# A change to a kernel

A Trainium2 kernel in raw Bass. Each change is traced through the code before it is run; then its result is given, and at the end why.

## The inputs

The reference program's inputs, by name, type and shape:

~~~text
L0_attn_x: float32 [4, 512, 256]
L0_attn_W_q: float32 [256, 256]
L0_attn_W_k: float32 [256, 256]
L0_attn_W_v: float32 [256, 256]
L0_attn_W_o: float32 [256, 256]
L0_ffn_Wr: float32 [256, 12]
L0_ffn_br: float32 [12]
L0_ffn_w1: float32 [12, 256, 640]
L0_ffn_b1: float32 [12, 640]
L0_ffn_w2: float32 [12, 640, 256]
L0_ffn_b2: float32 [12, 256]
L0_ffn_Wp1: float32 [256, 128]
L0_ffn_bp1: float32 [128]
L0_ffn_Wp2: float32 [128, 1]
L0_ffn_bp2: float32 [1]
L1_attn_kv_k: float32 [32, 128, 256]
L1_attn_kv_v: float32 [32, 128, 256]
L1_attn_Wq: float32 [256, 256]
L1_attn_Wo: float32 [256, 256]
L1_ffn_gate_w: float32 [8, 256]
L1_ffn_w_gate: float32 [8, 256, 176]
L1_ffn_w_up: float32 [8, 256, 176]
L1_ffn_w_down: float32 [8, 176, 256]
L1_ffn_shgate_w: float32 [256]
L1_ffn_shw_gate: float32 [256, 352]
L1_ffn_shw_up: float32 [256, 352]
L1_ffn_shw_down: float32 [352, 256]
~~~

## The kernel

This version passes the check below. Parts that the changes do not touch are left out, as marked.

~~~python
from contextlib import ExitStack
import concourse.bass as bass
from concourse import mybir
F32 = mybir.dt.float32
F32R = mybir.dt.float32r
BF16 = mybir.dt.bfloat16
F16 = mybir.dt.float16
U32 = mybir.dt.uint32
I32 = mybir.dt.int32
ACT = mybir.ActivationFunctionType
ALU = mybir.AluOpType
X = mybir.AxisListType.X
P = 128
D = 256
KD = D // P
NB = 4
S = 512
NT = NB * S // P
TB = S // P
# ... lines 20 to 24 left out
HEADS, DH = 16, 16
KEYS = 4096
NKT = KEYS // P
HG = 4
NG = HEADS // HG
PARTS = 3
QP = 2
SIDE = 3
HALF = 64
ROWS = SIDE * DH + QP
Q_PART = [0, 0, 1]
K_PART = [0, 1, 0]
NP = HG // 2
VC = DH + 1
# ... lines 39 to 44 left out
def build(nc, a, out):
    with ExitStack() as ctx:
        arrivals = ctx.enter_context(ExitStack())
        def sb(name, shape, dt=F32, stack=ctx, side=None):
            return stack.enter_context(nc.sbuf_tensor(name, shape, dt, side=side))
        def sem(name):
            return ctx.enter_context(nc.semaphore(name))
        ps = ctx.enter_context(nc.psum_tensor("banks", [P, 8, 512], F32))
        kparts = nc.dram_tensor("key_parts", [QP, D, KEYS], F32, kind="Internal").ap()
        qparts = nc.dram_tensor("query_parts", [QP, D, NB * S], F32, kind="Internal").ap()
        normed = nc.dram_tensor("normed_rows", [NB * S, D], F32, kind="Internal").ap()
        placed = nc.dram_tensor("expert_rows", [TOP0 * NB * S + NBLK * P, D], F32, kind="Internal").ap()
# ... lines 57 to 101 left out
        def f32(t):
            return t.bitcast(F32)
# ... lines 104 to 120 left out
        def norm_apply(dve, n, rows, L):
# ... lines 122 to 124 left out
            for t in range(TB):
                nc.vector.tensor_scalar(L.xn[:, t, :], rows(t), L.meanvar[:, t, 0:1], L.rstd[:, t:t + 1],
                                        ALU.subtract, ALU.mult).then_inc(L.norm_done, 1)
# ... lines 128 to 130 left out
        def norm_pool(pool, n, L):
            pool.wait_ge(L.var_done, n + 1)
            nc.gpsimd.tensor_tensor(L.rstd[:], L.vareps[:], mhalf[:], ALU.pow).then_inc(L.rstd_done, 1)
# ... lines 134 to 146 left out
        main = Lane("", 0, xn, xnT, ctx)
# ... lines 148 to 154 left out
        def choose_start(ch, nt, ne, z_ready):
# ... lines 156 to 159 left out
            nc.vector.tensor_tensor(z[:, 0:nt, 0:ne], z[:, 0:nt, 0:ne], spread(zmax, nt, ne), ALU.subtract).then_inc(z_ready, 1)
# ... lines 161 to 180 left out
        with ExitStack() as l0:
# ... lines 182 to 250 left out
            with ExitStack() as at:
                scale = float(D) ** -0.5
                class AttnLane(Lane):
                    def __init__(self, c):
# ... lines 255 to 263 left out
                        (self.q_mm, self.k_mm, self.v_mm, self.score_mm, self.pT_mm, self.pv_mm, self.proj_mm, self.route_mm,
                         self.q_taken, self.k_taken, self.v_taken, self.nmax_done, self.p_done, self.pT_act, self.pT_dve,
                         self.o_taken, self.rrec_done, self.x_done, self.rows_out) = self.attn_sems = sems(" ".join(n + tag for n in (
                             "q_mm k_mm v_mm score_mm pT_mm pv_mm proj_mm route_mm q_taken k_taken v_taken nmax_done "
                             "p_done pT_act pT_dve o_taken rrec_done x_done rows_out").split()))
                lanes = [AttnLane(c) for c in range(2)]
                assert NB % 2 == 0
                with nc.Fori(0, NB // 2) as b2i:
                    def rows_of(c):
                        return lambda t: x[:, bass.ds(2 * TB * b2i + TB * c + t, 1), :].rearrange("p o d -> p (o d)")
                    with nc.Block() as block:
                        @block.sync
                        def _(sp):
# ... lines 277 to 280 left out
                            for c, L in enumerate(lanes):
                                sp.wait_ge(L.norm_done, 2 * TB)
                                sp.dma_start(normed.rearrange("(t p) d -> p t d", p=P)[:, bass.ds(2 * TB * b2i + TB * c, TB), :],
                                             L.xn[:]).then_inc(L.rows_out, 16)
                            for L in lanes:
                                sp.wait_ge(L.rows_out, 16)
                        @block.gpsimd
                        def _(pool):
                            for L in lanes:
                                norm_pool(pool, 0, L)
                            for L in lanes:
                                norm_pool(pool, 1, L)
                        @block.tensor
                        def _(pe):
                            def project(L, w, bank, done):
                                for m in range(KD):
# ... lines 297 to 299 left out
                                    mm.then_inc(done, 1)
# ... lines 301 to 315 left out
                            def scores(L):
                                pe.wait_ge(L.k_taken, KD)
                                for i in range(TB):
                                    if i >= 2:
                                        pe.wait_ge(L.v_taken, i - 1)
                                    for m in range(KD):
                                        mm = nc.tensor.matmul(ps[:, L.bank + i, :], L.qT[:, m, i * P:(i + 1) * P], L.kT[:, m, :],
                                                              start=(m == 0), stop=(m == KD - 1))
                                    mm.then_inc(L.score_mm, 1)
# ... lines 325 to 361 left out
                            scores(one)
                            scores(two)
# ... lines 364 to 440 left out
            with ExitStack() as ex:
# ... lines 442 to 477 left out
                ksp = [se(f"ksp{i}", [P, QP, KD, KC], F32R) for i in range(2)]
# ... lines 479 to 508 left out
                def owners_of(engine, nb):
                    _, values = nc.values_load_multi_w_load_instructions(
                        owner_i[0:1, nb:min(nb + LOADED, NBLK)], engines=[engine], min_val=0, max_val=E0 - 1,
                        skip_runtime_bounds_check_because="a count from 0 that the vector engine has clamped to the last expert")
                    return list(values)
                LOADED = 4
                with nc.Block() as block:
                    @block.sync
                    def _(sp):
                        cols = lambda n: slice(n * KC, (n + 1) * KC)
                        sp.wait_ge(owners_ready, 1)
                        for b in range(NBLK):
# ... lines 521 to 534 left out
                            if b in KEY_STORE:
                                n = KEY_STORE[b]
                                sp.wait_ge(key_parts, n + 1)
                                if n >= 1:
                                    sp.wait_ge(keys_out, 16 * QP * n)
                                for s in range(QP):
                                    sp.dma_start(kparts[s].rearrange("(k p) c -> p k c", p=P)[:, :, cols(n)],
                                                 f32(ksp[n % 2][:, s])).then_inc(keys_out, 16)
                        sp.wait_ge(keys_out, 16 * QP * NKC)
# ... lines 544 to 653 left out
                    def _(act):
# ... lines 655 to 659 left out
                        for b in range(NBLK):
# ... lines 661 to 670 left out
                            if b in KEY_SPLIT:
                                n = KEY_SPLIT[b]
                                act.wait_ge(keys_in, 16 * (n + 1))
                                if n >= 2:
                                    act.wait_ge(keys_out, 16 * QP * (n - 1))
# ... lines 676 to 685 left out
                    def _(dve):
# ... lines 687 to 695 left out
                        tt(dtop[:], top[:, :, 0:TOP0], top[:, :, 0:1].to_broadcast([P, NT, TOP0]), ALU.subtract).then_inc(z_ready, 1)
# ... lines 697 to 704 left out
                        ch(tt(tiles_base[:], tiles_run[:], tiles_sum[:], ALU.subtract))
# ... lines 706 to 710 left out
                        ch(tt(first_block[:], last_block[:], nblocks[:], ALU.subtract))
# ... lines 712 to 797 left out
                        for b in range(NBLK):
# ... lines 799 to 805 left out
                            if b in KEY_SPLIT:
                                n = KEY_SPLIT[b]
                                dve.wait_ge(keys_high, n + 1)
                                tt(ksp[n % 2][:, 1], kf[n % 2][:], f32(ksp[n % 2][:, 0]), ALU.subtract).then_inc(key_parts, 1)
# ... lines 810 to 823 left out
        gate_in, rows1_out = sems("gate_in rows1_out")
# ... lines 825 to 833 left out
        def store_rows(sp, b, n):
            sp.wait_ge(main.norm_done, TB * (n + b + 1))
            sp.dma_start(normed.rearrange("(t p) d -> p t d", p=P)[:, TB * b:TB * (b + 1), :], xn[:]).then_inc(rows1_out, 16)
        with ExitStack() as l1:
            l1_used = []
            def l1_sems(names):
                made = [l1.enter_context(nc.semaphore(n)) for n in names.split()]
                l1_used.extend(made)
                return made
            kst = [sb(f"kst{i}", [P, NP, KEYS], F32R, l1) for i in range(2)]
            qst = [sb(f"qst{i}", [P, NP, S], F32R, l1) for i in range(NB)]
            vcur = [sb(f"vcur{i}", [P, NKT, HG, VC], F32, l1) for i in range(2)]
            pring = sb("pring", [P, 2 * HG, S], F32, l1)
            osb = sb("osb", [P, S], F32, l1)
            bc = sb("bc", [P, S], F32, l1)
            sums = sb("sums", [P, HG * S // P], F32, l1)
            recs = nc.dram_tensor("reciprocals", [HG, S], F32).ap()
# ... lines 851 to 859 stand in the diff
            rows_out, rows_in, max_done, high_done, low_done, rows_ready = l1_sems(
                "rows_out rows_in max_done high_done low_done rows_ready")
            q_mm, q_taken, q_split, q_left, q_stored, x_done = l1_sems("q_mm q_taken q_split q_left q_stored x_done")
            def load_ones(sp, i, done):
                for r in range(2):
# ... lines 865 to 870 stand in the diff
                        src = kparts[K_PART[s]].rearrange("(q a r) c -> a r q c", a=2, r=DH)[r, :, g * NP:(g + 1) * NP, :]
                        sp.dma_start(f32(kst[i][r * HALF + s * DH:r * HALF + (s + 1) * DH, :, cols]), src[:, :, cols]).then_inc(done, 16)
            def load_values(sp, g, h):
                c = (g * HG + h) * DH
                sp.dma_start(vcur[g % 2][:, :, h, 0:DH], a["v"].rearrange("(t p) d -> p t d", p=P)[:, :, c:c + DH]
                             ).then_inc(v_loaded[g % 2], 16)
            ZC = 64
            zeros = sb("zeros", [QP, ZC], F32, l1)
            zeros_set, = l1_sems("zeros_set")
            Q_DMAS = 2 * (SIDE + 1)
            def load_queries(sp, i, g):
                for r in range(2):
                    for s in range(SIDE):
                        src = qparts[Q_PART[s]].rearrange("(q a r) c -> a r q c", a=2, r=DH)[r, :, g * NP:(g + 1) * NP,
                                                                                            i * S:(i + 1) * S]
                        sp.dma_start(f32(qst[i][r * HALF + s * DH:r * HALF + (s + 1) * DH]), src).then_inc(q_loaded[i], 16)
                    row = r * HALF + SIDE * DH
                    sp.dma_start(f32(qst[i][row:row + QP]).rearrange("o h s -> o (h s)").rearrange("o (n c) -> o n c", c=ZC),
# ... lines 889 to 902 stand in the diff
                for r in range(2):
                    rows = slice(r * HALF, r * HALF + ROWS)
                    mm = nc.tensor.matmul(ps[:, base + r, :], qst[i][rows, hp, qt * P:(qt + 1) * P],
                                          keys[rows, hp, kb * 512:(kb + 1) * 512], start=True, stop=True)
                return mm
            def max_reduce(u, B, base):
                qt, kb, hp = u // 16, (u % 16) // 2, u % 2
                return nc.vector.tensor_reduce(maxp[:, :, hp, qt, kb], ps[:, base:base + 2, :], X, ALU.max)
            steps = [0]
            def max_total(B):
# ... lines 913 to 927 stand in the diff
                def half_queries(m):
                    for k in range(KD):
                        mm = nc.tensor.matmul(ps[:, 2 + m, :], wqt[:, k, m * P:(m + 1) * P], xnT[:, k, :],
                                              start=(k == 0), stop=(k == KD - 1))
                    mm.then_inc(q_mm, 1)
                def take_queries(act, b):
                    for m in range(KD):
                        act.wait_ge(q_mm, KD * b + m + 1)
                        if m == 0:
                            act.wait_ge(q_stored, 16 * KD * b)
                        nc.scalar.copy(qsp[:, 0, m], ps[:, 2 + m, :]).then_inc(q_split, 1)
                        if b >= 2:
                            act.wait_ge(q_left, KD * (b - 1) + m + 1)
                        nc.scalar.copy(qf[:, m, :], ps[:, 2 + m, :]).then_inc(q_taken, 1)
                def leave(eng, ops, b, m):
                    eng.wait_ge(q_split, KD * b + m + 1)
                    eng.wait_ge(q_taken, KD * (b - 1) + m + 1)
                    ops.tensor_tensor(qsp[:, 1, m], qf[:, m], f32(qsp[:, 0, m]), ALU.subtract).then_inc(q_left, 1)
# ... lines 946 to 961 left out
                APPLY = {16: 2, 34: 3}
                PIECE = {u0 + (i if i < TB else 5 + 2 * (i - TB)): (n, i) for u0, n in ((0, 1), (18, 2), (36, 3)) for i in range(TB + KD)}
                with nc.Block() as block:
                    @block.sync
                    def _(sp):
                        sp.wait_ge(zeros_set, 1)
                        load_ones(sp, 0, keys_in0)
                        load_keys(sp, 0, 0, keys_in0, slice(0, FEW))
                        load_keys(sp, 0, 0, keys_in1, slice(FEW, KEYS))
                        for b in range(NB):
                            store_queries(sp, b)
                            if b == 1:
                                for h in range(HG):
                                    load_values(sp, 0, h)
                        sp.wait_ge(q_stored, 16 * KD * NB)
# ... lines 977 to 984 stand in the diff
                        norm_pool(pool, 0, main)
                        nc.gpsimd.memset(bc[:], 1.0)
                        for i in range(2):
                            nc.gpsimd.memset(vcur[i][:, :, :, DH], 1.0)
                        pool.wait_ge(fac_done, 1)
                        for b in range(1, NB):
                            tiles = slice(TB * b, TB * (b + 1))
                            nc.gpsimd.tensor_scalar(acc[:, tiles, :], acc[:, tiles, :], fac[:, b:b + 1], None, ALU.mult).then_inc(scaled, 1)
                            pool.wait_ge(scaled, b)
                            nc.gpsimd.tensor_tensor(x[:, tiles, :], x[:, tiles, :], acc[:, tiles, :], ALU.add).then_inc(x_done, 1)
                            if b == 1:
                                norm_pool(pool, 1, main)
                        for b in range(1, NB):
                            if b > 1:
                                norm_pool(pool, b, main)
# ... lines 1000 to 1002 left out
                    def _(pe):
# ... lines 1004 to 1010 left out
                        norm_tensor(pe, 0, main)
                        pe.wait_ge(main.taken, KD)
                        half_queries(0)
                        half_queries(1)
                        pe.wait_ge(keys_in0, 16 * (2 * SIDE + 2))
                        pe.wait_ge(q_loaded[0], 16 * Q_DMAS)
                        for u in range(NU):
                            if u in PIECE:
                                b, i = PIECE[u]
                                if i < TB:
                                    turn_tile(pe, b, i, main)
                                else:
                                    if i == TB:
                                        pe.wait_ge(main.taken, KD * (b + 1))
# ... lines 1025 to 1031 left out
                            if u == 4:
                                pe.wait_ge(keys_in1, 16 * 2 * SIDE)
                            max_unit(u, 0, kst[0], 4 + 2 * (u % 2)).then_inc(max_mm, 1)
                    @block.scalar
                    def _(act):
                        act.wait_ge(step, 4)
                        nc.scalar.activation(ephi[:], phi[:], ACT.Exp, scale=-1.0).then_inc(ephi_done, 1)
                        for b in range(NB):
                            norm_scalar(act, b, main)
# ... lines 1041 to 1043 left out
                    def _(dve):
# ... lines 1045 to 1061 left out
                        def stats_of(b):
                            norm_stats(dve, b, lambda t: x[:, TB * b + t, :], main)
                        def apply_of(b):
                            norm_apply(dve, b, lambda t: x[:, TB * b + t, :], main)
# ... lines 1066 to 1071 left out
                        for m in range(KD):
# ... lines 1073 to 1075 left out
                            nc.vector.tensor_tensor(qsp[:, 1, m], ps[:, 2 + m, :], f32(qsp[:, 0, m]), ALU.subtract).then_inc(q_left, 1)
                        dve.wait_ge(x_done, 1)
                        stats_of(1)
                        apply_of(1)
                        for u in range(NU):
                            if u in STATS:
                                dve.wait_ge(x_done, STATS[u])
                                stats_of(STATS[u])
                            if u in APPLY:
                                apply_of(APPLY[u])
                            dve.wait_ge(max_mm, u + 1)
                            max_reduce(u, 0, 4 + 2 * (u % 2)).then_inc(max_taken, 1)
                        dve.wait_ge(max_taken, NU)
                        max_total(0).then_inc(max_done, 1)
                        max_high(dve, 0)
                        max_low(dve, 0)
                        max_turned(dve, 0)
                        steps[0] = ch.n
            wgu = sb("wgu", [P, KD, E1, 2, H1], F32, arrivals, "right")
# ... lines 1095 to 1102 stand in the diff
                for B in range(BATCHES - 1):
                    begin, end = B * NKT - (AHEAD if B else 0), (B + 1) * NKT - AHEAD
                    done = 0 if B else EARLY
                    for u in range(done, NU):
                        plan[begin + (u - done) * (end - begin) // (NU - done)].append(("max", B + 1, u))
                for b, kts in enumerate(FRONTS):
# ... lines 1109 to 1115 stand in the diff
            stage_in, score_mm, exp_done, value_mm, sums_taken, unit_mm, unit_taken, sums_in, rec_done, recs_out, spread_in, out_done, packed, late_in = \
                l1_sems("stage_in score_mm exp_done value_mm sums_taken unit_mm unit_taken sums_in rec_done recs_out spread_in "
                        "out_done packed late_in")
            LAST_SCORE = (BATCHES - 1) * NKT * HG
            LAST_UNIT = len(first) + sum(len(ev) for ev in plan[:(BATCHES - 1) * NKT])
            WIDE = 5
            def score_bank(n):
                return n % 3 if n < LAST_SCORE else (n - LAST_SCORE) % WIDE
            def unit_bank(n):
                return 3 + 2 * (n % 2) if n < LAST_UNIT else WIDE
            def wait_unit(eng, n):
                eng.wait_ge(unit_taken, n + 1)
            def fold_sums(sp, B):
                sp.wait_ge(sums_taken, B + 1)
                for j in range(HG):
                    sp.dma_start(sums[32 * j:32 * (j + 1), :], osb[32 * j + DH:32 * j + DH + 1, :].rearrange("o (n c) -> o n c", n=32)
                                 ).then_inc(sums_in, 16)
            def spread_recs(sp, B):
                sp.wait_ge(rec_done, B + 1)
                sp.dma_start(recs.rearrange("j (n c) -> (j n) c", n=32), sums[:]).then_inc(recs_out, 16)
                sp.wait_ge(recs_out, 16 * (B + 1))
                for j in range(HG):
                    sp.dma_start(bc[32 * j:32 * j + DH, :], recs[j:j + 1, :].to_broadcast([DH, S])).then_inc(spread_in, 16)
            def pack(sp, B):
                g, i = divmod(B, NB)
                sp.wait_ge(out_done, B + 1)
                for j in range(HG):
                    row = (g % 2) * HG * DH + j * DH
                    sp.dma_start(aT[row:row + DH, i, g // 2, :], osb[32 * j:32 * j + DH, :]).then_inc(packed, 16)
            def halves(G):
                ev = plan[G]
                return ev[:(len(ev) + 1) // 2], ev[(len(ev) + 1) // 2:]
            with nc.Block() as block:
                @block.sync
                def _(sp):
                    for B in range(BATCHES):
# ... lines 1152 to 1158 stand in the diff
                                load_queries(sp, NB - 1, g)
# ... lines 1160 to 1166 stand in the diff
                                    for h, w in enumerate(("wg", "wu")):
                                        sp.dma_start(wgu[:, k, :, h, :], a[w][k * P:(k + 1) * P, 0:E1 * H1].rearrange("p (e h) -> p e h", e=E1)
                                                     ).then_inc(late_in, 16)
                                        sp.dma_start(wsgu[:, k, h, :], a[w][k * P:(k + 1) * P, E1 * H1:E1 * H1 + HS1]).then_inc(late_in, 16)
                                sp.dma_start(wsd[:, 0:SC - 1, :], a["wd"][E1 * H1:E1 * H1 + (SC - 1) * P].rearrange("(c p) d -> p c d", p=P)
                                             ).then_inc(late_in, 16)
                                sp.dma_start(wsd[0:SR, SC - 1, :], a["wd"][E1 * H1 + (SC - 1) * P:E1 * H1 + HS1]).then_inc(late_in, 16)
                        if g + 1 < NG:
# ... lines 1175 to 1180 stand in the diff
                            pack(sp, B - 1)
# ... lines 1182 to 1194 stand in the diff
                    for B in range(BATCHES - 1):
                        if B == BATCHES - 2:
                            norm_pool(pool, NB, main)
                        pool.wait_ge(spread_in, 16 * HG * (B + 1))
                        nc.gpsimd.tensor_tensor(osb[:], osb[:], bc[:], ALU.mult).then_inc(out_done, 1)
                    for b in range(1, NB - 1):
                        norm_pool(pool, NB + b, main)
                @block.tensor
                def _(pe):
                    units = 0
                    def scores(B, kt, j):
                        g, i = divmod(B, NB)
                        n = (B * NKT + kt) * HG + j
# ... lines 1208 to 1215 stand in the diff
                        nc.tensor.matmul(ps[:, score_bank(n), :], kst[g % 2][rows, j // 2, kt * P:(kt + 1) * P], qst[i][rows, j // 2, :],
                                         start=True, stop=True).then_inc(score_mm, 1)
                    def values(G, half):
                        B, kt = divmod(G, NKT)
                        g = B // NB
                        cols = slice(half * S // 2, (half + 1) * S // 2)
                        if half == 0:
                            if kt == 0 and B % NB == 0:
                                pe.wait_ge(v_loaded[g % 2], 16 * HG * (g // 2 + 1))
                            pe.wait_ge(exp_done, HG * (G + 1))
                            if kt == 0 and B:
                                pe.wait_ge(sums_taken, B)
                        for j in range(HG):
                            mm = nc.tensor.matmul(ps[32 * j:32 * j + VC, 7, cols], vcur[g % 2][:, kt, j, :],
                                                  pring[:, (G % 2) * HG + j, cols], start=(kt == 0 and half == 0),
                                                  stop=(kt == NKT - 1 and half == 1), skip_group_check=True)
                        if half:
                            mm.then_inc(value_mm, 1)
                    def front_products(pe, b, n, bank):
                        if n in (2, 4):
                            wait_unit(pe, units - 1)
                        if n in (0, 1):
                            if n == 0:
                                pe.wait_ge(packed, 16 * HG * (BATCHES - NB + b + 1))
# ... lines 1240 to 1243 left out
                        elif n in (2, 3):
                            pe.wait_ge(main.norm_done, TB * (NB + b + 1))
# ... lines 1246 to 1252 left out
                    def unit(kind, i, u):
                        nonlocal units
                        base = unit_bank(units)
                        if units >= 2:
                            wait_unit(pe, units - 2)
                        if units >= LAST_UNIT:
                            wait_unit(pe, units - 1)
                        if kind == "max":
                            g = i // NB
                            if u == 0:
                                pe.wait_ge(q_loaded[i % NB], 16 * Q_DMAS * (g + 1))
                                if i % NB == 0:
                                    pe.wait_ge(stage_in, 16 * (2 * SIDE * g + 2))
                            mm = max_unit(u, i % NB, kst[g % 2], base)
                        elif kind == "front":
                            mm = front_products(pe, i, u, base)
                        elif kind == "turn_out":
                            pe.wait_ge(sums_taken, i + 1)
                            for t in range(TB):
                                mm = nc.tensor.transpose(ps[:, base, t * P:(t + 1) * P], osb[:, t * P:(t + 1) * P], ident[:])
                        else:
                            for t in range(TB):
                                mm = nc.tensor.transpose(ps[:, base, t * P:(t + 1) * P], bc[:, t * P:(t + 1) * P], ident[:])
                        mm.then_inc(unit_mm, 1)
                        units += 1
                    for e in first:
                        unit(*e)
# ... lines 1280 to 1286 stand in the diff
                        for e in one:
                            unit(*e)
                        if G:
                            values(G - 1, 0)
                        scores(B, kt, 2)
                        scores(B, kt, 3)
                        for e in two:
                            unit(*e)
                        if G:
                            values(G - 1, 1)
                    values(BATCHES * NKT - 1, 0)
                    values(BATCHES * NKT - 1, 1)
                    for e in tail:
                        unit(*e)
                @block.scalar
                def _(act):
                    for G in range(BATCHES * NKT):
                        B, kt = divmod(G, NKT)
                        if B and kt == 1:
                            act.wait_ge(value_mm, NKT * B)
                            if B > 1:
                                act.wait_ge(packed, 16 * HG * (B - 1))
                            nc.scalar.copy(osb[:], ps[:, 7, :]).then_inc(sums_taken, 1)
                        for j in range(HG):
                            n = G * HG + j
                            act.wait_ge(score_mm, n + 1)
                            if G >= 2 and j == 0:
                                act.wait_ge(value_mm, G - 1)
                            nc.scalar.activation(pring[:, n % (2 * HG), :], ps[:, score_bank(n), :], ACT.Exp,
                                                 scale=float(DH) ** -0.5).then_inc(exp_done, 1)
                    act.wait_ge(value_mm, NKT * BATCHES)
                    act.wait_ge(packed, 16 * HG * (BATCHES - 1))
                    nc.scalar.copy(osb[:], ps[:, 7, :]).then_inc(sums_taken, 1)
                @block.vector
                def _(dve):
                    ch = Chain(dve, steps[0])
                    units = 0
                    def unit(kind, i, u):
                        nonlocal units
                        base = unit_bank(units)
                        dve.wait_ge(unit_mm, units + 1)
                        if kind == "max":
                            max_reduce(u, i, base).then_inc(unit_taken, 1)
                            if u == NU - 1:
# ... lines 1331 to 1336 stand in the diff
                            view = ps[:, base, :].rearrange("p (t h c) -> p t h c", t=TB, h=HG)
                            ch(nc.vector.reciprocal(orec[:], view[:, :, :, DH]))
                            ch.wait()
                            dst = bc[:].rearrange("p (t q h d) -> p t q h d", t=TB, q=2, h=HG)[:, :, (NG - 1) % 2]
                            for t in range(TB):
                                w = nc.vector.tensor_tensor(dst[:, t], view[:, t, :, 0:DH],
                                                            orec[:, t, :].unsqueeze(2).to_broadcast([P, HG, DH]), ALU.mult)
                            w.then_inc(unit_taken, 1)
                        else:
                            rows = slice((NG - 1) % 2 * HG * DH, (NG - 1) % 2 * HG * DH + HG * DH)
                            nc.vector.tensor_copy(aT[rows, NB - 1, (NG - 1) // 2, :], ps[rows, base, :]).then_inc(unit_taken, 1)
                        units += 1
                    def reciprocals(B):
                        dve.wait_ge(sums_in, 16 * HG * (B + 1))
                        nc.vector.reciprocal(sums[:], sums[:]).then_inc(rec_done, 1)
                    def front_results(b, n, bank):
# ... lines 1353 to 1355 left out
                        elif n in (0, 1):
# ... lines 1357 to 1360 left out
                            if n == 1:
                                wait_unit(dve, units)
                                norm_stats(dve, NB + b, rows, main)
                                dve.wait_ge(main.rstd_done, NB + b + 1)
                                if b:
                                    dve.wait_ge(rows1_out, 16 * b)
                                for t in range(TB):
                                    nc.vector.tensor_scalar(xn[:, t, :], rows(t), main.meanvar[:, t, 0:1], main.rstd[:, t:t + 1],
                                                            ALU.subtract, ALU.mult).then_inc(main.norm_done, 1)
                        else:
                            take_logits(ch, bank, b, unit_taken)
                    RECIPROCAL = 14
                    for e in first:
                        unit(*e)
                    for G in range(BATCHES * NKT):
                        B, kt = divmod(G, NKT)
                        if B and kt == (RECIPROCAL if B < BATCHES - 1 else 5):
# ... lines 1378 to 1387 stand in the diff
        with ExitStack() as l3:
            def s3(name, shape, dt=F32):
                return sb(name, shape, dt, l3)
            def l3_sems(names):
                return [l3.enter_context(nc.semaphore(n)) for n in names.split()]
            (z, ez, zmax, zsum, zrec, probs, top, topi, topf, dtop, etop, tsum, trec, wtop, hit, whit) = choice_buffers(l3, NT, "_1")
            ezs, sgate = s3("ezs", [P, NT]), s3("sgate", [P, NT])
            wd = s3("wd", [HC, E1, 2, D])
            upto_i, upto = s3("upto1_i", [P, P], I32), s3("upto1", [P, P])
            token_i, token = s3("token1_i", [P, NT], I32), s3("token1", [P, NT])
            fill_i, fill = s3("fill1_i", [P, NT], I32), s3("fill1", [P, NT])
            spare_i, spare = s3("spare1_i", [P, NBLK1], I32), s3("spare1", [P, NBLK1])
            earlier = s3("earlier1", [P, P])
            carry = s3("carry1", [P, E1, NT])
            hsum = s3("hsum1", [P, NT, E1])
            tiles_sum, tiles_run, tiles_base, over = (s3(n, [P, E1, NT]) for n in ("tiles_sum1", "tiles_run1", "tiles_base1", "over1"))
# ... lines 1404 to 1458 left out
            with nc.Block() as block:
                @block.sync
                def _(sp):
                    for c in range(2):
                        sp.dma_start(wd[:, :, c, :], a["wd"][0:E1 * H1].rearrange("(e c r) d -> c r e d", e=E1, c=2)[c]).then_inc(wd_in, 16)
                    sp.wait_ge(main.norm_done, TB)
                    sp.dma_start(normed.rearrange("(t p) d -> p t d", p=P)[:, TB * LB:TB * NB, :], xn[:]).then_inc(rows1_out, 16)
# ... lines 1466 to 1477 left out
                def _(pool):
# ... lines 1479 to 1490 left out
                    norm_pool(pool, 0, main)
# ... lines 1492 to 1510 left out
                    pool.wait_ge(rows1_out, 16 * NB)
# ... lines 1512 to 1519 left out
                def _(pe):
                    experts = {}
                    def load_owners(b):
# ... lines 1523 to 1525 left out
                        _, values = nc.values_load_multi_w_load_instructions(
                            owner_i[0:1, b:b + n], engines=[mybir.EngineType.PE], min_val=0, max_val=E1 - 1,
                            skip_runtime_bounds_check_because="a count from 0 that the vector engine has clamped to the last expert")
                        for i, v in enumerate(values):
                            experts[b + i] = v
                    LOADED = 4
                    def front_step(n):
# ... lines 1533 to 1539 left out
                        elif n in (2, 3):
                            pe.wait_ge(main.norm_done, TB)
# ... lines 1542 to 1688 left out
                def _(dve):
                    ch = Chain(dve)
                    tt = nc.vector.tensor_tensor
                    for n in range(5):
# ... lines 1693 to 1695 left out
                        elif n in (0, 1):
# ... lines 1697 to 1699 left out
                            if n == 1:
                                dve.wait_ge(f_taken, 2)
                                norm_stats(dve, 0, rows3, main)
                                norm_apply(dve, 0, rows3, main)
# ... lines 1704 to 1714 left out
                    tt(z[:, :, 0:E1], z1[:], spread(zmax, NT, E1), ALU.subtract).then_inc(z_ready, 1)
# ... lines 1716 to 1736 left out
                    ch(tt(tiles_base[:], tiles_run[:], tiles_sum[:], ALU.subtract))
# ... lines 1738 to 1742 left out
                    ch(tt(first_block[:], last_block[:], nblocks[:], ALU.subtract))
# ... lines 1744 to 1837 left out
def kernel(**inputs):
# ... lines 1839 to 1858 left out
    for k, v in arrays.items():
        v = _np.ascontiguousarray(v)
        feed[f"in_{k}"] = v
        aps[k] = nc.dram_tensor(f"in_{k}", v.shape, _mybir.dt.from_np(v.dtype), kind="ExternalInput").ap()
    out = nc.dram_tensor("out_x", (NB * S, D), _mybir.dt.float32, kind="ExternalOutput").ap()
# ... lines 1864 to 1866 left out
~~~

## The check

Each version is built for the chip and then run in the instruction-level simulator with its race detector on. The run must end, and the outputs must be finite and agree with the reference within bounds. A version can fail by a data race, a semaphore race, a deadlock, NaN or inf, wrong values, a read of memory that it has not written, or a refusal by the build. The simulator fills memory that was never written with NaN and refuses most reads of bytes that still belong to an earlier tile.

## Change 1, to the kernel above

~~~diff
--- before.py
+++ after.py
@@ -851,9 +851,9 @@
             orec = sb("orec", [P, TB, HG], F32, l1)
             maxp = sb("maxp", [P, 2, NP, TB, KEYS // 512], F32, l1)
             mneg = sb("mneg", [P, HG * TB], F32, l1)
-            mparts = sb("mparts", [P, QP, HG * TB], F32R, l1)
+            mparts = sb("mparts", [P, 2, QP, NP * TB], F32R, l1)
             mrows = sb("mrows", [P, QP * HG * TB], F32, l1)
-            maxima = nc.dram_tensor("maxima", [P, QP * HG * TB], F32).ap()
+            maxima = nc.dram_tensor("maxima", [2, QP, NP * S], F32).ap()
             q_loaded = l1_sems(" ".join(f"q_loaded{i}" for i in range(NB)))
             v_loaded = l1_sems("v_loaded0 v_loaded1")
             keys_in0, max_mm, max_taken = l1_sems("keys_in0 max_mm max_taken")
@@ -865,6 +865,15 @@
                     row = r * HALF + SIDE * DH
                     sp.dma_start(f32(kst[i][row:row + QP]).rearrange("o h c -> o (h c)").rearrange("o (n c) -> o n c", c=P),
                                  ones[0:QP, :].unsqueeze(1).to_broadcast([QP, NP * KEYS // P, P])).then_inc(done, 16)
+            def load_keys_in_turn(sp, i, g, done, before):
+                n = before
+                for r in range(2):
+                    for s in range(SIDE):
+                        sp.wait_ge(done, 16 * n)
+                        src = kparts[K_PART[s]].rearrange("(q a r) c -> a r q c", a=2, r=DH)[r, :, g * NP:(g + 1) * NP, :]
+                        sp.dma_start(f32(kst[i][r * HALF + s * DH:r * HALF + (s + 1) * DH]), src).then_inc(done, 16)
+                        n += 1
+                sp.wait_ge(done, 16 * n)
             def load_keys(sp, i, g, done, cols=slice(0, KEYS)):
                 for r in range(2):
                     for s in range(SIDE):
@@ -889,14 +898,12 @@
                                  zeros[:].unsqueeze(1).to_broadcast([QP, NP * S // ZC, ZC])).then_inc(q_loaded[i], 16)
             def store_maxima(sp, B):
                 sp.wait_ge(rows_ready, B + 1)
-                sp.dma_start(maxima, mrows[:]).then_inc(rows_out, 16)
+                sp.dma_start(maxima.rearrange("r s (n q j) -> q (r s n) j", q=4, j=32), mrows[:]).then_inc(rows_out, 16)
             def load_maxima(sp, B):
                 sp.wait_ge(rows_out, 16 * (B + 1))
                 for r in range(2):
-                    for s in range(QP):
-                        row, n = r * HALF + SIDE * DH + s, (s * 2 + r) * NP * TB
-                        sp.dma_start(f32(qst[B % NB][row:row + 1]).rearrange("o h (t q j) -> o (h t) q j", t=TB, q=4),
-                                     maxima.rearrange("(q n) j -> n q j", q=4)[n:n + NP * TB]).then_inc(rows_in, 16)
+                    row = r * HALF + SIDE * DH
+                    sp.dma_start(f32(qst[B % NB][row:row + QP]).rearrange("s h c -> s (h c)"), maxima[r]).then_inc(rows_in, 16)
             NU = TB * (KEYS // 512) * (HG // 2)
             def max_unit(u, i, keys, base):
                 qt, kb, hp = u // 16, (u % 16) // 2, u % 2
@@ -913,15 +920,16 @@
                 return nc.vector.tensor_reduce(mneg[:], maxp[:].rearrange("p r h t k -> p (r h t) k"), X, ALU.max, negate=True)
             def max_high(dve, B):
                 dve.wait_ge(max_done, B + 1)
-                nc.vector.tensor_copy(mparts[:, 0, :], mneg[:]).then_inc(high_done, 1)
+                nc.vector.tensor_copy(mparts[:, :, 0], mneg[:].rearrange("p (r n) -> p r n", r=2)).then_inc(high_done, 1)
             def max_low(dve, B):
                 dve.wait_ge(high_done, B + 1)
-                nc.vector.tensor_tensor(mparts[:, 1, :], mneg[:], f32(mparts[:, 0, :]), ALU.subtract).then_inc(low_done, 1)
+                nc.vector.tensor_tensor(mparts[:, :, 1], mneg[:].rearrange("p (r n) -> p r n", r=2), f32(mparts[:, :, 0]), ALU.subtract
+                                        ).then_inc(low_done, 1)
             def max_turned(dve, B):
                 dve.wait_ge(low_done, B + 1)
                 if B:
                     dve.wait_ge(rows_out, 16 * B)
-                nc.vector.transpose(mrows[:], f32(mparts[:]).rearrange("p s n -> p (s n)")).then_inc(rows_ready, 1)
+                nc.vector.transpose(mrows[:], f32(mparts[:]).rearrange("p r s n -> p (r s n)")).then_inc(rows_ready, 1)
             with ExitStack() as qs:
                 qf = sb("qf", [P, KD, S], F32, qs)
                 qsp = sb("qsp", [P, QP, KD, S], F32R, qs)
@@ -977,8 +985,6 @@
                         for b in range(1, NB - 1):
                             sp.wait_ge(q_loaded[b], 16 * Q_DMAS)
                         sp.wait_ge(v_loaded[0], 16 * HG)
-                        store_maxima(sp, 0)
-                        load_maxima(sp, 0)
                     @block.gpsimd
                     def _(pool):
                         nc.gpsimd.memset(zeros[:], 0.0).then_inc(zeros_set, 1)
@@ -1095,8 +1101,8 @@
             wsgu = sb("wsgu", [P, KD, 2, HS1], F32, arrivals, "right")
             wsd = sb("wsd", [P, SC, D], F32, arrivals, "right")
             aT = acc[:].rearrange("p t d -> p (t d)").rearrange("p (b k s) -> p b k s", b=NB, k=KD)
-            FRONTS = [[0, 1, 5, 6, 8], [4, 7, 12, 13, 15], [11, 14, 19, 20, 23]]
-            AHEAD = 6
+            FRONTS = [[-4, -3, -1, 0, 1], [2, 3, 6, 7, 9], [11, 12, 15, 16, 18]]
+            AHEAD = 4
             BATCHES = NG * NB
             def schedule():
                 plan = [[] for _ in range(BATCHES * NKT)]
@@ -1109,7 +1115,7 @@
                     for n, kt in enumerate(kts):
                         plan[(BATCHES - 1) * NKT + kt].append(("front", b, n))
                 return plan
-            EARLY = 8
+            EARLY = 6
             plan = schedule()
             first = [("max", 1, u) for u in range(EARLY)]
             tail = [("turn_out", BATCHES - 1, 0), ("turn_back", BATCHES - 1, 0)]
@@ -1152,7 +1158,9 @@
                         g, i = divmod(B, NB)
                         if i == 0:
                             if g == 0:
-                                sp.wait_ge(rows_in, 16 * 2 * QP)
+                                store_maxima(sp, 0)
+                                load_maxima(sp, 0)
+                                sp.wait_ge(rows_in, 16 * 2)
                                 load_queries(sp, NB - 1, 0)
                             if g:
                                 sp.wait_ge(score_mm, NKT * HG * B)
@@ -1160,7 +1168,7 @@
                             if g + 1 < NG:
                                 if g == 0:
                                     load_ones(sp, 1, stage_in)
-                                load_keys(sp, (g + 1) % 2, g + 1, stage_in)
+                                load_keys_in_turn(sp, (g + 1) % 2, g + 1, stage_in, 2 + 2 * SIDE * g)
                             else:
                                 sp.dma_start(wgate[:], a["gateT"].rearrange("(k p) e -> p k e", p=P)).then_inc(gate_in, 16)
                                 for k in range(KD):
@@ -1175,6 +1183,8 @@
                             if g and i == 0:
                                 sp.wait_ge(value_mm, NKT * B)
                             load_values(sp, g + 1, i)
+                        if B == BATCHES - 1:
+                            store_rows(sp, 0, NB)
                         if B:
                             fold_sums(sp, B - 1)
                             spread_recs(sp, B - 1)
@@ -1182,13 +1192,13 @@
                         if B + 1 < BATCHES:
                             store_maxima(sp, B + 1)
                             load_maxima(sp, B + 1)
-                            sp.wait_ge(rows_in, 16 * 2 * QP * (B + 2))
+                            sp.wait_ge(rows_in, 16 * 2 * (B + 2))
                         if g + 1 < NG and i < NB - 1:
                             sp.wait_ge(score_mm, NKT * HG * (B + 1))
                             load_queries(sp, i, g + 1)
-                    for b in range(NB - 1):
+                    for b in range(1, NB - 1):
                         store_rows(sp, b, NB)
-                        sp.wait_ge(rows1_out, 16 * (b + 1))
+                    sp.wait_ge(rows1_out, 16 * (NB - 1))
                     sp.wait_ge(late_in, 16 * (4 * KD + 2))
                 @block.gpsimd
                 def _(pool):
@@ -1208,8 +1218,8 @@
                         if n >= LAST_SCORE + WIDE:
                             pe.wait_ge(exp_done, n - WIDE + 1)
                         elif n >= LAST_SCORE + 3:
-                            wait_unit(pe, units - 2)
-                            wait_unit(pe, units - 1)
+                            wait_unit(pe, LAST_UNIT - 2)
+                            wait_unit(pe, LAST_UNIT - 1)
                         elif n >= 3:
                             pe.wait_ge(exp_done, n - 2)
                         rows = slice((j % 2) * HALF, (j % 2) * HALF + ROWS)
@@ -1280,7 +1290,15 @@
                     for G in range(BATCHES * NKT):
                         B, kt = divmod(G, NKT)
                         if kt == 0:
-                            pe.wait_ge(rows_in, 16 * 2 * QP * (B + 1))
+                            pe.wait_ge(rows_in, 16 * 2 * (B + 1))
+                        if B == BATCHES - 1:
+                            for j in range(HG):
+                                scores(B, kt, j)
+                            for e in plan[G]:
+                                unit(*e)
+                            values(G - 1, 0)
+                            values(G - 1, 1)
+                            continue
                         one, two = halves(G)
                         scores(B, kt, 0)
                         scores(B, kt, 1)
@@ -1331,6 +1349,8 @@
                                 wait_unit(dve, units)
                                 max_total(i).then_inc(max_done, 1)
                                 max_high(dve, i)
+                                max_low(dve, i)
+                                max_turned(dve, i)
                         elif kind == "front":
                             front_results(i, u, base)
                         elif kind == "turn_out":
@@ -1378,10 +1398,6 @@
                             reciprocals(B - 1)
                         for e in plan[G]:
                             unit(*e)
-                        if B + 1 < BATCHES and kt == NKT - AHEAD:
-                            max_low(dve, B + 1)
-                        if B + 1 < BATCHES and kt == NKT - AHEAD + 1:
-                            max_turned(dve, B + 1)
                     for e in tail:
                         unit(*e)
             clear(step, *main.norm_sems, *l1_used)
~~~

### Trace

1. Hunks in order.
- mparts becomes [P, 2, QP, 8] and maxima becomes DRAM [2, QP, 1024].
- load_keys_in_turn is new: it loads kst one DMA at a time on stage_in.
- store_maxima and load_maxima use new views; load has 2 DMAs instead of 4 on rows_in.
- max_high, max_low and max_turned are re-indexed.
- store/load of batch 0 move from the end of the first block to SP iteration 0 of the second.
- FRONTS, AHEAD (6 to 4) and EARLY (8 to 6) change.
- rows_in waits become 32 per batch.
- Key loads of the second block go in turn.
- store_rows(sp, 0, NB) moves into iteration 15, before fold_sums(14). The later store loop starts at 1, with one final rows1_out wait of 48.
- Waits before score banks 3 and 4 name LAST_UNIT.
- PE issues batch 15 as four scores, then units, then values.
- DVE runs max_low and max_turned inside unit NU-1.

2. Does the new maxima layout carry the right numbers? mparts has 2*2*8 = 32 columns ordered (r s n), n = h*4+t. The 32x32 block transpose puts mparts[32q+j, (r s n)] at mrows[32q+(r s n), j]. The store view sends that to maxima[r, s, n*128 + 32q + j], which is h*512 + t*128 + query. The load copies maxima[r], [2, 1024], onto rows row:row+2, seen as "s (h c)". Values agree with the old meaning. The store pairs [4, 32, 32] with [128, 32]: 4096 elements each. The builder's treatment of unequal ranks is not fully printed, though fold_sums already pairs [1, 32, 16] with [32, 16]; some doubt stays.

3. rows_in counts. Each load gives 2*16 = 32. SP waits 32 at B=0 and 32*(B+2) after load(B+1); PE waits 32*(B+1). For B=0 that is 32, for B=7 256, for B=15 512, all equal to what is issued. SP waits for one load before the next store, so maxima is not overwritten under a read, and no other batch's increments can meet the wait.

4. Does max_turned in the last max unit hang? It waits rows_out 16*B, meaning store(B-1). For B=1 the unit is u=63 at slot 57*28//58 = 27, and store(0) is at the head of SP iteration 0, needing rows_ready 1 from the first block. For B=15 the last unit is at slot 475, in batch 14, whose scores already needed rows_in of batch 14. The wait on rows_out is met. The low_done wait separates max_low from the transpose on the same engine.

5. load_keys_in_turn: g=0 starts with n=2 after the two load_ones DMAs and ends at 8; g=1 starts at 8 and ends at 14; g=2 at 14 and 20. PE waits 16*(6g+2): 128 for g=1, 224 for g=2. The counts match. Overwriting kst[(g+1)%2] follows `sp.wait_ge(score_mm, NKT * HG * B)`. SP waits only on its own DMAs there.

6. Scores of batch 15. n = LAST_SCORE+3 uses bank 3 and +4 bank 4. Units before LAST_UNIT used banks 3 to 6, and `wait_unit(pe, LAST_UNIT - 2)` with LAST_UNIT - 1 covers the last on either pair. Later units use 5, values use 7. Banks are separate. These waits are needed because units counted in batch 15 no longer line up with `units`.

7. Front b=0: kt -4, -3, -1, 0, 1 are slots 476, 477, 479, 480, 481. n=0 waits packed 16*4*13, so pack(12), issued in SP iteration 13. n=1 on DVE waits rstd_done 5. Pool reaches `norm_pool(pool, NB, main)` at its B=14 trip, after the B=13 multiply, fed by SP iteration 14. DVE had done reciprocals(13) at kt=14 of batch 14, slot 462. So norm_done reaches 20, and store_rows(0) in SP iteration 15 goes through. No cycle yet.

8. Front b=1: [2, 3, 6, 7, 9] gives slots 482, 483, 486, 487, 489. n=0 waits packed 16*4*14, pack(13) in SP iteration 14: met. n=1 is now at slot 483, kt=3; in the old list it was at kt=7. Its DVE part is `norm_stats(dve, NB + b, rows, main)` then `dve.wait_ge(main.rstd_done, NB + b + 1)`, threshold 6. Who gives the sixth? The first block's norm_pool calls 0 to 3 give 4, and the call with NB gives 5. The sixth is norm_pool(5), in `for b in range(1, NB - 1)` after Pool's whole multiply loop.

9. What holds Pool before it? Trip B=14 of that loop: `pool.wait_ge(spread_in, 16 * HG * (B + 1))`, 960. Those increments come from spread_recs(14) in SP iteration 15, which begins with `sp.wait_ge(rec_done, B + 1)`, 15. rec_done is incremented only by reciprocals on DVE, and reciprocals(14) is issued at `kt == (RECIPROCAL if B < BATCHES - 1 else 5)`, slot 485. DVE is still at slot 483, two trips earlier.

10. Could any step slip past? DVE's waits are met in program order; the Trainium skill gives VectorE and GpSimd strict FIFO queues. So DVE at 483 waits for Pool, Pool for SP's spread, SP for DVE's reciprocal at 485. spread_in stands at 14*64 = 896, rec_done at 14, rstd_done at 5. Nothing else printed increments them. In the old schedule n=1 at kt=7 came after kt=5, which kept the cycle open. PE then stalls too: front (1, 2) needs norm_done 24.

11. Remaining places. DVE's rows1_out wait of 16 for b=1 would be met by the moved store_rows(0), and 32 for b=2 by store_rows(1) after pack(14). Those are sound by themselves. Releasing xn to the DVE for b=1 follows that wait, so no race is seen there.

12. Weighing. The cycle DVE slot 483, Pool trip 14, SP iteration 15 is independent of timing and is met on every schedule. Numerical content and PSUM banks look right up to it. The only earlier rival is a build refusal of the store's unequal shapes, possible but not shown. Forecast: the run stops in batch 15 as a deadlock.

Verdict before the run: it deadlocks (chance of passing: 3 in 100).

### Result

The version deadlocked.

~~~text
DeadlockException: Deadlock detected!
simulate(): machine quiescent with 43 timeline(s) still parked — deadlock:
  core 0 I-10212: parked on SemWait { wait: SyncWait { sync_type: semaphore, id: 249, ant_name: Some("rec_done"), wait_mode: sem_ge_imm, wait_value: Some(15), wait_reg: None }, receive_overhead_ns: 0 }
  core 0 I-10262: parked on SemWait { wait: SyncWait { sync_type: semaphore, id: 251, ant_name: Some("spread_in"), wait_mode: sem_ge_imm, wait_value: Some(960), wait_reg: None }, receive_overhead_ns: 35 }
  core 0 I-21514: parked on SemWait { wait: SyncWait { sync_type: semaphore, id: 110, ant_name: Some("ln_norm"), wait_mode: sem_ge_imm, wait_value: Some(24), wait_reg: None }, receive_overhead_ns: 29 }
[cut]
~~~

## Trying a fix

Steps 8 to 10 found this cycle: SP's rec_done 15 and Pool's spread_in 960, with PE's ln_norm 24 stalled too. DVE's rstd_done wait lies beyond the cut. Issuing reciprocals(14) at kt=3, before that slot's units, breaks it and keeps the new FRONTS; no other front precedes its producer.

~~~diff
--- before.py
+++ after.py
@@ -1395,5 +1395,5 @@
                     for G in range(BATCHES * NKT):
                         B, kt = divmod(G, NKT)
-                        if B and kt == (RECIPROCAL if B < BATCHES - 1 else 5):
+                        if B and kt == (RECIPROCAL if B < BATCHES - 1 else 3):
                             reciprocals(B - 1)
                         for e in plan[G]:
~~~

At slot 483 reciprocals(14) needs only sums_in 960, which follows the ACT copy at slot 481 and value_mm 480. SP can then spread, Pool multiplies and gives the sixth rstd_done, and pack(14) serves front b=2 at slot 491. All counts stay. The remaining risk is a race or wrong values in batch 15 or later, which the deadlock hid; the printed waits order those accesses. Chance of passing: 85 in 100.

The patched version passed the check.

The run confirms that the reciprocal at kt = 3 opens the cycle, and the patched version was not run on a chip. It is a cure: the new lists and all counts stay. It gives up the chance for front (1, 1) to take its statistics before the sums of batch 14 arrive, and its sixth `norm_pool` still follows that batch's multiply. No other printed place needs the same mend.

## Why change 1 failed

An in-order engine may not wait, through other engines, for something that it issues itself only later. The rule comes from the code's waits, with the Trainium skill's strict FIFO queues for VectorE and GpSimd. Before the change, front (1, 1) at kt = 7 stood behind the reciprocal at kt = 5, so the order of the slots alone protected it. A chip would hang in the same cycle (not run).

The trace in hindsight. Steps 8 to 10 decided it and hold: slot 483 against slot 485, with rstd_done at 5, spread_in at 896 and rec_done at 14.

The last sentence of step 6 is false. In batch 15 `units` is never below LAST_UNIT, so the old `wait_unit(pe, units - 1)` waited at least as far as the new one. The new names only avoid waiting on a later unit at LAST_SCORE + 4, and safety did not need them. This did not touch the verdict.

The run reached the simulator, so the build accepted the maxima views doubted in step 2. The pass of the patched version covers the new layout, the in-turn key loads and the bank waits in the simulator only. The body of `norm_stats` and part of `front_results` are left out; that the statistics raise var_done before the wait is inferred there.

To carry over. When work is moved to an earlier slot on an in-order engine, check each wait inside it: the engine that answers must not need, through any chain, something the first engine issues after that wait, be it in a later slot or later in the same one. Here that meant comparing the front's kt with the reciprocal's kt and with the place of Pool's matching call.
